# A change to a kernel

A Trainium2 kernel in raw Bass. Each change is traced through the code before it is run; then its result is given, and at the end why.

## The inputs

The reference program's inputs, by name, type and shape:

~~~text
x: float32 [2048, 512]
src: int32 [67584]
dst: int32 [67584]
edge_attr_16: float32 [67584, 16]
edge_weight: float32 [67584]
L0_gnn_Wq: float32 [512, 512]
L0_gnn_bq: float32 [512]
L0_gnn_Wk: float32 [512, 512]
L0_gnn_bk: float32 [512]
L0_gnn_Wv: float32 [512, 512]
L0_gnn_bv: float32 [512]
L0_gnn_Wo: float32 [512, 512]
L0_gnn_bo: float32 [512]
L0_gnn_We: float32 [16, 8]
L0_gnn_be: float32 [8]
L1_gnn_W1: float32 [512, 512]
L1_gnn_b1: float32 [512]
L1_gnn_W2: float32 [512, 512]
L1_gnn_b2: float32 [512]
L1_gnn_W3: float32 [512, 512]
L1_gnn_b3: float32 [512]
L2_gnn_W: float32 [512, 512]
L2_gnn_b: float32 [512]
L3_gnn_weight: float32 [512, 512]
~~~

## The kernel

This version passes the check below. Parts that the changes do not touch are left out, as marked.

~~~python
from contextlib import ExitStack
import numpy as np
import concourse.bass as bass
from concourse import mybir
from concourse.alu_op_type import AluOpType as ALU
F32, F32R, BF16, F16 = mybir.dt.float32, mybir.dt.float32r, mybir.dt.bfloat16, mybir.dt.float16
I32, U32 = mybir.dt.int32, mybir.dt.uint32
ACT = mybir.ActivationFunctionType
AX = mybir.AxisListType
P = 128
N = 2048
D = 512
E = 67584
ED = 16
H = 8
HD = D // H
GN = 64
NT = N // P
KT = D // P
# ... lines 20 to 24 left out
GTILES = NUNIT // P
CPT = GN // GTILES
BATCH = HGRAPH
NBATCH = P // BATCH
EPP = E // P
# ... lines 30 to 37 left out
    def of(self, instruction, by=1):
        instruction.then_inc(self.sem, by)
        self.value += by
        return self, self.value
def wait(engine, *marks):
    for mark in marks:
        if mark is None:
            continue
        if isinstance(mark, list):
            wait(engine, *mark)
            continue
        signals, value = mark
        if signals.seen.get(id(engine), 0) < value:
            engine.wait_ge(signals.sem, value)
            signals.seen[id(engine)] = value
# ... lines 53 to 68 left out
def scales_from_moments(nc, by_dve, by_act, moments, rstd, shift):
    dve, act = nc.vector, nc.scalar
    wait(dve, (by_dve, by_dve.value))
    mark = by_dve.of(dve.tensor_scalar(rstd[:], moments[:, :, 1], LN_EPS, None, ALU.add))
    wait(act, mark)
    mark = by_act.of(act.sqrt(rstd[:], rstd[:]))
    wait(dve, mark)
    mark = by_dve.of(dve.reciprocal(rstd[:], rstd[:]))
    wait(dve, mark)
    return by_dve.of(dve.scalar_tensor_tensor(shift[:], moments[:, :, 0], -1.0, rstd[:], ALU.mult, ALU.mult))
def edge_prep(nc, io, keep):
    pe, dve, act, pool, sp = nc.tensor, nc.vector, nc.scalar, nc.gpsimd, nc.sync
    by_pe, by_dve, by_act, by_pool = (Signals(nc, f"prep_{x}") for x in ("pe", "dve", "act", "pool"))
    with ExitStack() as mem:
# ... lines 83 to 87 left out
        dst_i = sb("dst_i", [P, EPP], I32)
        dst_next = sb("dst_next", [P, EPP], I32)
        step_f = sb("step_f", [P, EPP], F32)
        graph_i = sb("graph_i", [P, EPP], I32)
        class_i = sb("class_i", [P, EPP], I32)
        graph_key = sb("graph_key", [P, EPP], BF16)
        class_key = sb("class_key", [P, EPP], BF16)
        ew = sb("ew", [P, EPP], F32)
        we_diag = sb("we_diag", [P, H, 8], F32)
        be_row = sb("be_row", [P, H], F32)
        attr_t = sb("attr_t", [P, 2, 512], F32)
        iota_hist = sb("iota_hist", [P, GN, 66], BF16)
        graph_hot = sb("graph_hot", [P, 2, NGRAPH, 66], BF16)
        class_hot = sb("class_hot", [P, 2, GN, 66], BF16)
# ... lines 102 to 104 left out
        x_part = sb("x_part", [P, 2, 4, D], F32)
# ... lines 106 to 112 left out
        last = P - 1
# ... lines 114 to 120 left out
        got_we = in_we.of(sp.dma_start(be_row[:], io["L0_gnn_be"].unsqueeze(0).to_broadcast([P, H])), 16)
# ... lines 122 to 125 left out
        in_next.of(sp.dma_start(dst_next[0:last, :], io["dst"][1:1 + last * EPP].rearrange("(p j) -> p j", p=last)), 16)
        got_next = in_next.of(sp.dma_start(dst_next[last:P, 0:EPP - 1], io["dst"][1 + last * EPP:E].unsqueeze(0)), 16)
# ... lines 128 to 133 left out
        nblk8 = EPP // 8
        per = 4
        turned_free, eb_free, attr_t_free = [None, None], [None, None], [None, None]
        turned = {}
        rec_view = io["rec_dram"][0:E, :].rearrange("(p j) f -> p j f", p=P)
        def turn_attr(i0):
            s = i0 // per % 2
            blocks = range(i0, min(i0 + per, nblk8))
# ... lines 142 to 144 left out
            for i in blocks:
                mm = pe.transpose(turn_ps[:, s, (i - i0) * P:(i - i0 + 1) * P], attr[:, i * P:(i + 1) * P], ident[:])
# ... lines 147 to 149 left out
            turned_free[s] = turned[i0] = by_act.of(act.copy(attr_t[:, s, cols], turn_ps[:, s, cols]))
        def edge_bias(i0):
            n = min(8, nblk8 - i0)
            e = (i0 // 8) % 2
            if i0 == 0:
                turn_attr(0)
            wait(pe, got_we, eb_free[e])
            for j0 in range(i0, i0 + n, per):
                s = j0 // per % 2
                turn_attr(j0 + per)
                wait(pe, turned[j0])
                for i in range(j0, min(j0 + per, nblk8)):
                    mm = pe.matmul(eb_ps[:, e, (i - i0) * 64:(i - i0 + 1) * 64], attr_t[:, s, (i - j0) * P:(i - j0 + 1) * P],
                                   we_diag[:].rearrange("p h e -> p (h e)"), start=True, stop=True)
                attr_t_free[s] = by_pe.of(mm)
            wait(dve, attr_t_free[s], got_we)
            eb = eb_ps[:, e, 0:n * 64].rearrange("p (b h e) -> p b e h", h=H, e=8)
            out = rec[:, i0 * 8:(i0 + n) * 8, 3:3 + H].rearrange("p (b e) h -> p b e h", e=8)
            eb_free[e] = by_dve.of(dve.tensor_tensor(out, eb, be_row[:].unsqueeze(1).unsqueeze(1).to_broadcast([P, n, 8, H]), ALU.add))
            wait(sp, eb_free[e], fields_set)
            return out_rec.of(sp.dma_start(rec_view[:, 8 * i0:8 * (i0 + n)], rec[:, 8 * i0:8 * (i0 + n)]), 16)
        made_iota = by_pool.of(pool.iota(iota_hist[:], pattern=[[1, GN], [0, 66]], base=0, channel_multiplier=0, allow_small_or_imprecise_dtypes=True))
# ... lines 172 to 174 left out
        p_i = by_dve.of(dve.tensor_scalar(class_i[:], dst_i[:], GN - 1, None, ALU.bitwise_and))
# ... lines 176 to 180 left out
        def hist_hots(c):
            wait(dve, used[c % 2])
            cols = slice(c * 66, (c + 1) * 66)
            by_dve.of(dve.tensor_tensor(graph_hot[:, c % 2], iota_hist[:, 0:NGRAPH],
                                        graph_key[:, cols].unsqueeze(1).to_broadcast([P, NGRAPH, 66]), ALU.is_equal))
            hots[c] = by_dve.of(dve.tensor_tensor(class_hot[:, c % 2], iota_hist[:],
                                                  class_key[:, cols].unsqueeze(1).to_broadcast([P, GN, 66]), ALU.is_equal))
        hist_hots(0)
        for c in range(EPP // 66):
            if c + 1 < EPP // 66:
                hist_hots(c + 1)
            wait(pe, hots[c])
            for j in range(66):
                mm = pe.matmul(hist_ps[0:NGRAPH, 0:GN], graph_hot[:, c % 2, :, j], class_hot[:, c % 2, :, j],
                               start=c == 0 and j == 0, stop=c == EPP // 66 - 1 and j == 65)
# ... lines 196 to 201 left out
            if c >= 3:
                edge_bias(8 * (c - 3))
        moments = stats[:, 6 * NT:8 * NT].rearrange("p (t two) -> p t two", two=2)
        parts_seen = [0]
        def norm_part():
            i = parts_seen[0]
            parts_seen[0] += 1
            wait(dve, x_got[i])
            for t in range(4 * i, 4 * i + 4):
                mark = by_dve.of(dve.bn_stats(stats[:, 6 * t:6 * t + 6], x_part[:, i % 2, t % 4]))
            if i + 2 < NT // 4:
                wait(sp, mark)
                x_got.append(in_x[i % 2].of(sp.dma_start(x_part[:, i % 2], x_view[:, 4 * i + 8:4 * i + 12, :]), 16))
# ... lines 215 to 224 stand in the diff
        span_i = small_i[0:NGRAPH, 0:GN]
        wait(dve, used[(EPP // 66 - 1) % 2])
        cnt_set = a = by_dve.of(dve.tensor_copy(cnt, hist_ps[0:NGRAPH, 0:GN]))
        by_dve.of(dve.memset(ones, 1.0))
# ... lines 229 to 234 stand in the diff
        wait(pe, a, lowered)
        c0 = by_pe.of(pe.matmul(misc_ps[0:NGRAPH, 0:1], low[0:NGRAPH], row[0:NGRAPH], start=True, stop=True))
        wait(dve, c0)
        a = by_dve.of(dve.tensor_copy(base[:, 0:1], misc_ps[0:NGRAPH, 0:1]))
        wait(dve, a)
        a = by_dve.of(dve.tensor_tensor_scan(end, ones, cnt, base[:, 0:1], ALU.mult, ALU.add))
# ... lines 241 to 259 left out
        a = by_dve.of(dve.tensor_scalar(flag, viol_all, 0.0, None, ALU.is_le))
        b = by_dve.of(dve.tensor_scalar(rounds, span_all, 1.0, -float(E // WHALF), ALU.max, ALU.add))
        wait(dve, a, b)
        a = by_dve.of(dve.tensor_tensor(rounds, rounds, flag, ALU.mult))
# ... lines 264 to 269 stand in the diff
                           start=True, stop=True)
        a = by_pe.of(mm)
        dis1 = keep["dis1"]
        wait(dve, a)
        a = by_dve.of(dve.tensor_scalar(dis1[:], misc_ps[:, 256:256 + NT], 1.0, 1.0, ALU.add, ALU.max))
        wait(act, a)
        a = by_act.of(act.sqrt(dis1[:], dis1[:]))
        wait(dve, a)
        by_dve.of(dve.reciprocal(dis1[:], dis1[:]))
        mask = small[:, 8 * GN:9 * GN]
# ... lines 280 to 285 stand in the diff
                                           pattern=[[0, GTILES], [-HGRAPH, CPT]], channel_multiplier=1))
        wait(pool, m0)
        masked = by_pool.of(pool.affine_select(out=mask, in_=mask, compare_op=ALU.is_ge, fill=0.0, base=HGRAPH - 1,
                                               pattern=[[0, GTILES], [HGRAPH, CPT]], channel_multiplier=-1))
        wait(dve, keep["constants"])
        for z in range(2):
            a = by_dve.of(dve.tensor_copy(graph_of[:, z].rearrange("p (c b) -> p c b", c=CPT),
                                          ident[0:NGRAPH, z * HGRAPH:(z + 1) * HGRAPH].unsqueeze(1).to_broadcast([NGRAPH, CPT, HGRAPH])))
        wait(pe, a, b)
        for z in range(2):
            mm = pe.matmul(misc_ps[:, 8 + z * GN:8 + (z + 1) * GN], graph_of[:, z], first, start=True, stop=True)
        spread = by_pe.of(mm)
        wait(dve, spread, masked)
        for z in range(2):
            a = by_dve.of(dve.tensor_tensor(chosen, misc_ps[:, 8 + z * GN:8 + (z + 1) * GN], mask, ALU.mult))
            wait(dve, a)
            a = by_dve.of(dve.tensor_reduce(start_at[:, :, z:z + 1], chosen.rearrange("p (t c) -> p t c", t=GTILES), axis=AX.X, op=ALU.add))
            wait(dve, a)
# ... lines 304 to 313 stand in the diff
    pool = nc.gpsimd
    with ExitStack() as mem:
        sb = lambda *a: mem.enter_context(nc.sbuf_tensor(*a))
        ps = lambda *a: mem.enter_context(nc.psum_tensor(*a))
        place = keep["x"][:].rearrange("p t d -> p (t d)").bitcast(BF16)
        n_src = 2 * P * BATCH
        room = {
# ... lines 321 to 324 left out
            "eb_parts": sb("eb_parts", [P, 2, PARTS, H + 1, P], BF16),
# ... lines 326 to 328 left out
            "hot_eb": place[:, n_src:n_src + 2 * PARTS * H * NT * BATCH].rearrange("p (z h s g) -> p z h s g", z=2, s=NT, g=BATCH),
# ... lines 330 to 348 left out
        assert nums == list(range(nums[0], nums[0] + len(nums)))
# ... lines 350 to 356 left out
def build_round(nc, io, keep, room, signals, first):
    pe, dve, act, pool, sp = nc.tensor, nc.vector, nc.scalar, nc.gpsimd, nc.sync
    ident, count, bias, starts = keep["ident"], keep["count"], keep["bias"], keep["starts"]
    by_pe, by_dve, by_act, by_pool = (signals[x] for x in ("pe", "dve", "act", "pool"))
# ... lines 361 to 367 left out
    a = by_dve.of(dve.tensor_scalar(idx_f[:], starts[:], float(E), float(FIELDS), ALU.min, ALU.mult))
# ... lines 369 to 371 left out
    records = io["rec_dram"].rearrange("e f -> (e f)").unsqueeze(1)
# ... lines 373 to 384 left out
    def prep_fields(t):
# ... lines 386 to 388 left out
        for f0 in range(0, FIELDS, 4):
# ... lines 390 to 396 left out
            evacuated = turned_free[bank] = by_act.of(act.copy(
                fields[:, f0:f0 + n, :], turn_ps[:, bank, 0:n * P].rearrange("p (f g) -> p f g", f=n)))
    def prep_keys(t):
# ... lines 400 to 408 left out
        parts_done[s] = by_dve.of(dve.scalar_tensor_tensor(keys[:, s, 1], dlocal, float(P), ints[:, 2], ALU.mult, ALU.add))
    def part_copy(t, p):
        s = t % 2
        wait(act, evacuated, residual[0], *parts_free[s])
        copied[0] = by_act.of(act.copy(eb_parts[:, s, p], fields[:, 2:FIELDS, :]))
    def part_residual(t, p):
# ... lines 415 to 417 left out
        wait(dve, copied[0])
# ... lines 419 to 421 left out
    copied, residual = [None], [None]
# ... lines 423 to 426 left out
    def hots(n):
# ... lines 428 to 430 left out
        def key(k, c):
            return keys[:, ts, k, cols].unsqueeze(1).to_broadcast([P, c, BATCH])
# ... lines 433 to 436 left out
        def product(eng, by, p, h0=0, h1=H):
            wide = [P, h1 - h0, NT, BATCH]
            return by.of(eng.tensor_tensor(
                hot_eb[:, s, p * H + h0:p * H + h1], hot_tile[:, s].unsqueeze(1).to_broadcast(wide),
                eb_parts[:, ts, p, 1 + h0:1 + h1, cols].unsqueeze(2).to_broadcast(wide), ALU.mult))
# ... lines 442 to 452 left out
    def products(n, units):
        s = n % 2
        wait(pe, *made[n], *ps_free[s])
        for g in units:
            hs = hot_src[:, s, :, g]
            c = slice(g * CCOLS, (g + 1) * CCOLS)
            pe.matmul(cnt_ps[:, s, c], hs, hot_cnt[:, s, :, g], start=True, stop=True)
            for p in range(PARTS):
                pe.matmul(w_ps[:, s, c], hs, hot_w[:, s, p, :, g], start=p == 0, stop=p == PARTS - 1)
            for p in range(PARTS):
                mm = pe.matmul(bias_ps[:, s, 0:H * NT], hs, hot_eb[:, s, p * H:(p + 1) * H, :, g].rearrange("p h s -> p (h s)"),
                               start=g == 0 and p == 0, stop=g == BATCH - 1 and p == PARTS - 1)
        hot_free[s] = by_pe.of(mm)
    def evacuate(n):
# ... lines 467 to 469 left out
        slab = w_slab[:, z].rearrange("p (c h b) s -> p c b h s", c=4, h=2)[:, n % 4]
        from_w = w_ps[:, s].rearrange("p (b h s) -> p b h s", b=BATCH, h=2)
        slab_done[z] = by_act.of(act.copy(slab, from_w))
        to_count = count[:].rearrange("p s (h b m) -> p b h s m", h=2, m=GN)[:, :, :, :, n]
        from_count = cnt_ps[:, s].rearrange("p (b h s) -> p b h s", b=BATCH, h=2)
        to_bias, from_bias = bias[:, :, n], bias_ps[:, s, 0:H * NT]
        if first:
            by_act.of(act.copy(to_count, from_count))
            ps_free[s] = (by_act.of(act.copy(to_bias, from_bias)),)
# ... lines 479 to 488 left out
    def weight_chunk(m):
# ... lines 490 to 495 left out
        if first:
            wait(act, slab_free[q % 2], new_free[bank])
            turned_free[bank] = by_act.of(act.copy(w_new[:, bank], turn_ps[:, bank]))
# ... lines 499 to 515 left out
    last = GTILES * NBATCH - 1
    for n in range(last + 1):
        t, i = divmod(n, NBATCH)
        if n < last:
# ... lines 520 to 532 left out
        products(n, range(BATCH // 2))
        if n >= 4:
            weight_chunk(n - 4)
        products(n, range(BATCH // 2, BATCH))
# ... lines 537 to 544 left out
def attention(nc, io, keep):
    pe, dve, act, pool, sp = nc.tensor, nc.vector, nc.scalar, nc.gpsimd, nc.sync
    ident, x, rstd, shift = keep["ident"], keep["x"], keep["rstd"], keep["shift"]
    bias = keep["bias"][:].rearrange("p (h t) m -> p h t m", h=H)
    by_pe, by_dve, by_act, by_pool = (Signals(nc, f"att_{n}") for n in ("pe", "dve", "act", "pool"))
    with ExitStack() as mem:
# ... lines 551 to 553 left out
        wk, wv, wo = (sb(f"w{n}_sb", [P, KT, D], F32) for n in "kvo")
        bq_col, bk_col, bv_row, bo_row, got_b = (keep[n] for n in ("bq_col", "bk_col", "bv_row", "bo_row", "got_b"))
        h = sb("h0", [P, 2, D], F32)
        h_t = sb("h0_t", [P, KT, 2 * P], F32)
        q_t = sb("q_t", [P, KT, 2 * P], F32)
        k_t = sb("k_t", [P, KT, 2 * P], F32)
        v = sb("v", [P, 2, 2, D], F32)
        prob = sb("prob", [P, 2, D + GN], F32)
        prob_t = sb("prob_t", [P, 2, D], F32)
        att_t = sb("att_t", [P, KT, P], F32)
        stats = sb("stats1", [P, 8 * NT], F32)
        moments = stats[:, 6 * NT:8 * NT].rearrange("p (t two) -> p t two", two=2)
        row_max, row_sum = sb("row_max", [P, 2, H], F32), sb("row_sum", [P, 2, H], F32)
        proj_ps = ps("proj_ps", [P, 2, 512], F32)
        s_ps = ps("s_ps", [P, 2, 2, H // 2 * GN], F32)
# ... lines 569 to 573 left out
        def load_x(slab):
            x_got[slab] = Signals(nc, f"in_x{slab}").of(sp.dma_start(x[:, 2 * slab:2 * slab + 2, :], x_view[:, 2 * slab:2 * slab + 2, :]), 16)
# ... lines 576 to 581 left out
        for slab in range(2, SLABS):
            load_x(slab)
        scale = float(HD) ** -0.5
        wait(dve, got_b)
        bq_scaled = by_dve.of(dve.tensor_scalar(bq_col[:], bq_col[:], scale, None, ALU.mult))
# ... lines 587 to 593 stand in the diff
        def project(slab):
            nonlocal h_t_free, proj_n
            z = slab % 2
            for j in range(2):
                t = 2 * slab + j
                wait(act, x_got[slab], h_free[j])
                relued = by_act.of(act.activation(h[:, j], x[:, t, :], ACT.Relu, bias=shift[:, t:t + 1], scale=rstd[:, t:t + 1]))
                wait(pool, relued, got_b)
                x_plus[t] = by_pool.of(pool.tensor_tensor(x[:, t, :], x[:, t, :], bo_row[:], ALU.add))
                wait(pe, relued, pt_free[j])
# ... lines 604 to 607 left out
                pt_free[j] = turned = by_act.of(act.copy(h_t[:, :, j * P:(j + 1) * P], pt_ps[:, j].rearrange("p (k n) -> p k n", k=KT)))
                yield
            wait(pe, turned)
            done = []
            for w, n in ((wq, "q"), (wk, "k")):
                for m in range(KT):
# ... lines 614 to 619 left out
                    if n == "q":
                        wait(act, a, qk_free)
                        proj_free[s] = by_act.of(act.activation(q_t[:, m, :], proj_ps[:, s, 0:2 * P], ACT.Identity,
                                                                bias=bq_col[:, m:m + 1], scale=scale))
# ... lines 624 to 626 left out
                    if m == KT - 1:
                        done.append(proj_free[s])
                    yield
            for j in range(2):
# ... lines 631 to 638 left out
                if j == 1:
                    done.append(proj_free[s])
                yield
            slab_done[z] = done
        def scores(slab, j):
            nonlocal qk_free, s_free
            t = 2 * slab + j
            wait(pe, *slab_done[slab % 2], s_free)
            for g in range(2):
                nodes = slice(j * P + g * GN, j * P + (g + 1) * GN)
                for hd in range(H):
                    rows = slice(hd % 2 * HD, (hd % 2 + 1) * HD)
                    mm = pe.matmul(s_ps[g * GN:(g + 1) * GN, hd % 2, j, hd // 2 * GN:(hd // 2 + 1) * GN], q_t[rows, hd // 2, nodes],
                                   k_t[rows, hd // 2, nodes], start=True, stop=True)
            qk_free = by_pe.of(mm)
            p3 = prob[:, j, 0:D].rearrange("p (h m) -> p h m", h=H)
            wide = [P, H, GN]
            wait(dve, qk_free, prob_free[j])
            for odd in range(2):
                a = s_free = by_dve.of(dve.tensor_tensor(
                    p3.rearrange("p (h o) m -> p o h m", o=2)[:, odd], s_ps[:, odd, j].rearrange("p (h m) -> p h m", m=GN),
                    bias.rearrange("p (h o) t m -> p o h t m", o=2)[:, odd, :, t], ALU.add))
            wait(dve, a)
# ... lines 662 to 675 stand in the diff
            nonlocal prob_t_free, att_t_free, proj_n
            t, z = 2 * slab + j, slab % 2
            for odd in range(2):
                wait(pe, prob_done[j], pt_free[odd])
                for i in range(KT):
                    c = i * P + odd * GN
                    mm = pe.transpose(pt_ps[:, odd, i * P:(i + 1) * P], prob[:, j, c:c + P], ident[:])
                a = prob_free[j] = by_pe.of(mm)
                wait(act, a, prob_t_free)
                pt_free[odd] = by_act.of(act.copy(prob_t[:, odd], pt_ps[:, odd]))
                yield
            wait(pe, *pt_free, *av_free)
            for g in range(2):
                rows = slice(g * GN, (g + 1) * GN)
                for hd in range(H):
                    odd = (hd + g) % 2
                    block = (hd - odd) % H // 2
                    if g == 1:
                        block = (hd - 1 - odd) % H // 2
                    mm = pe.matmul(av_ps[hd % 2 * HD:(hd % 2 + 1) * HD, g, hd // 2 * GN:(hd // 2 + 1) * GN],
                                   v[rows, z, j, hd * HD:(hd + 1) * HD],
                                   prob_t[rows, odd, block * P + g * GN:block * P + (g + 1) * GN], start=True, stop=True)
                prob_t_free = v_free[z] = by_pe.of(mm)
                wait(act, prob_t_free, att_t_free)
                av_free[g] = by_act.of(act.copy(att_t[:, :, g * GN:(g + 1) * GN], av_ps[:, g, 0:KT * GN].rearrange("p (k n) -> p k n", k=KT)))
# ... lines 701 to 703 left out
            wait(pe, *av_free, proj_free[s], in_w["o"])
# ... lines 705 to 712 left out
            by_dve.of(dve.bn_aggr(moments[:, t, :], stats[:, 6 * t:6 * t + 6]))
            wait(sp, proj_free[s])
            stored[0] = out_x.of(sp.dma_start(io["x_dram"][t * P:(t + 1) * P, :], x[:, t, :]), 16)
            yield
        out_x, stored = Signals(nc, "out_x0"), [None]
        for _ in project(0):
            pass
        count = keep["count"]
        for t in range(NT):
            diag = count[:, t, t * P:(t + 1) * P]
            by_dve.of(dve.tensor_tensor(diag, diag, ident[:], ALU.add))
# ... lines 724 to 735 stand in the diff
            for _ in range(3):
                next(ending)
                next(following, None)
        next(ending)
        scales_from_moments(nc, by_dve, by_act, moments, rstd, shift)
        wait(sp, stored[0])
        nc.all_engine_barrier()
def graph_layers(nc, io, keep):
    pe, dve, act, pool, sp = nc.tensor, nc.vector, nc.scalar, nc.gpsimd, nc.sync
    ident, count = keep["ident"], keep["count"]
    by_pe, by_dve, by_act, by_pool = (Signals(nc, f"gcn_{n}") for n in ("pe", "dve", "act", "pool"))
    GROUPS, PER = 4, NT // 4
    COLS = PER * P
    with ExitStack() as mem:
        sb = lambda *a: mem.enter_context(nc.sbuf_tensor(*a))
        ps = lambda *a: mem.enter_context(nc.psum_tensor(*a))
        g = sb("g", [P, NT, 2, D], F32R)
        h_t = sb("h_gcn_t", [P, KT, N], F32)
        split = sb("split", [P, 3, KT * D], F32R)
        dis_row = sb("dis_row", [P, N], F32)
        tiles = sb("tiles", [P, PER, D], F32)
        h = sb("h_gcn", [P, 2, D], F32)
        dis1, dis2 = keep["dis1"], sb("dis2", [P, NT], F32)
        b_col = sb("b_col", [P, 2, KT], F32)
        b_row = sb("b_row", [P, D], F32)
        stats = sb("stats2", [P, 8 * PER], F32)
        rstd, shift = sb("rstd1", [P, PER], F32), sb("shift1", [P, PER], F32)
        banks = ps("banks", [P, 8, 512], F32)
        turn_ps, prod_ps, agg_ps = banks[:, 0:2], banks[:, 2:4], banks[:, 4:8]
        chunk = split[:, 0].rearrange("p (r c) -> p r c", r=4)
# ... lines 766 to 769 left out
        in_x, out_x = ([Signals(nc, f"{n}_x1_{i}") for i in range(PER)] for n in ("in", "out"))
        turn_free, prod_free, agg_free = [None] * 2, [None] * 2, [None] * PER
        chunk_free = [None] * 4
        tile_free = [[] for _ in range(PER)]
        h_free = [None, None]
        w_free = h_t_free = g_free = scales_free = None
        stored = [None] * NT
        x_got = [None] * PER
        def load_weights(name):
            for b in range(PER):
                wait(sp, *tile_free[b])
            return in_w.of(sp.dma_start(tiles[:], weight_view(io[name])), 16)
        def split_weights(k, got, place=tiles):
            wait(act, got, w_free)
            a = by_act.of(act.copy(w_parts[:, 0, k], place[:, k]))
# ... lines 785 to 788 left out
        def split_turned_weights(o, got):
# ... lines 790 to 793 left out
            turned = by_pe.of(mm)
            source = turn_ps[:, bank].rearrange("p (i o) -> p i o", i=KT)
            hi, lo = (w_parts[:, z, :, o * P:(o + 1) * P] for z in range(2))
            wait(act, turned, w_free)
            a = by_act.of(act.copy(hi, source))
            wait(dve, a)
            turn_free[bank] = by_dve.of(dve.tensor_tensor(lo, source, hi.bitcast(F32), ALU.subtract))
            tile_free[o] = [turned]
            return turn_free[bank]
        def load_x(t, b):
            wait(sp, stored[t], *tile_free[b])
            x_got[b] = in_x[b].of(sp.dma_start(tiles[:, b], x_view[:, t, :]), 16)
        def norm_scales(first, ready):
            slots = slice(first, first + len(ready))
            moments = stats[:, 6 * PER:].rearrange("p (t two) -> p t two", two=2)
            for b, mark in zip(range(first, PER), ready):
                wait(dve, mark)
                a = by_dve.of(dve.bn_stats(stats[:, 6 * b:6 * b + 6], tiles[:, b]))
            wait(dve, a)
            for b in range(slots.start, slots.stop):
                a = by_dve.of(dve.bn_aggr(moments[:, b], stats[:, 6 * b:6 * b + 6]))
            wait(dve, a, scales_free)
            a = by_dve.of(dve.tensor_scalar(rstd[:, slots], moments[:, slots, 1], LN_EPS, None, ALU.add))
            wait(act, a)
            a = by_act.of(act.sqrt(rstd[:, slots], rstd[:, slots]))
            wait(dve, a)
            a = by_dve.of(dve.reciprocal(rstd[:, slots], rstd[:, slots]))
            wait(dve, a)
            return by_dve.of(dve.scalar_tensor_tensor(shift[:, slots], moments[:, slots, 0], -1.0, rstd[:, slots], ALU.mult, ALU.mult))
        def relu_tile(b, normed, rstd_col=None, shift_col=None):
            nonlocal scales_free
            if rstd_col is None:
                rstd_col, shift_col = rstd[:, b:b + 1], shift[:, b:b + 1]
            wait(act, normed, h_free[b % 2])
            a = scales_free = by_act.of(act.activation(h[:, b % 2], tiles[:, b], ACT.Relu, bias=shift_col, scale=rstd_col))
            tile_free[b] = tile_free[b] + [a]
            return a
        def turn_tile(t, relued, by_graph):
# ... lines 832 to 838 left out
            if by_graph:
                for k in range(KT):
                    out = h_t[:, k].rearrange("p (v b) -> p v b", b=NGRAPH)[:, :, 2 * t:2 * t + 2]
                    a = by_act.of(act.copy(out, source[:, k].rearrange("p (b v) -> p v b", b=2)))
            else:
                a = by_act.of(act.copy(h_t[:, :, t * P:(t + 1) * P], source))
# ... lines 845 to 847 left out
        def split_h(t, h_ready):
            nonlocal split_n, h_t_free
            s = split_n % 2
            split_n += 1
            hi, lo = h_parts[:, s, 0], h_parts[:, s, 1]
            source = h_t[:, :, t * P:(t + 1) * P]
            wait(act, h_ready, chunk_free[2 * s], chunk_free[2 * s + 1])
            a = by_act.of(act.copy(hi, source))
# ... lines 856 to 862 stand in the diff
            wait(pe, split_done, w_ready, prod_free[s])
            passes = [(hi, k, 0) for k in range(KT)] + [(hi, k, 1) for k in range(KT)] + [(lo, k, 0) for k in range(KT)]
            for n, (part, k, z) in enumerate(passes):
# ... lines 866 to 871 stand in the diff
                done = by_dve.of(dve.tensor_tensor(result, result, bias_row, ALU.add))
            wait(act, done, g_free)
            hi, lo = g[:, t, 0], g[:, t, 1]
            if scale is None:
                a = by_act.of(act.copy(hi, result))
                wait(dve, a)
                b = by_dve.of(dve.tensor_tensor(lo, result, hi.bitcast(F32), ALU.subtract))
            else:
                a = by_act.of(act.activation(hi, result, ACT.Copy, scale=scale[:, t:t + 1]))
                wait(dve, a)
# ... lines 882 to 909 stand in the diff
                done = []
                for b in range(4):
                    if i == 0:
                        wait(pe, agg_free[b])
                    block = slice(b * P, (b + 1) * P)
                    for z in range(2):
                        lhs, rhs = (g[:, i, z, block], chunk[:, n % 4]) if turned else (chunk[:, n % 4, block], g[:, i, z])
                        mm = pe.matmul(agg_ps[:, b], lhs, rhs, start=i == 0 and z == 0, stop=i == NT - 1 and z == 1)
# ... lines 918 to 923 stand in the diff
                    f()
        for b in range(2):
            load_x(b, b)
        w_place = h_t[:, :, N - D:N]
        got = in_w.of(sp.dma_start(w_place, weight_view(io["L1_gnn_W1"])), 16)
        for b in range(2, PER):
            load_x(b, b)
        w_ready = [split_weights(k, got, w_place) for k in range(KT)]
        h_t_free = w_ready[-1]
        for b in range(PER):
# ... lines 934 to 937 left out
        got_b = in_b.of(sp.dma_start(b_row[:], io["L1_gnn_b3"].unsqueeze(0).to_broadcast([P, D])), 16)
        pair_relued = {}
        def relu_pair(pair):
            first = pair % 2 * 2
            for b in range(first, first + 2):
                t = 2 * pair + b - first
                tile_free[b] = []
                pair_relued[t] = relu_tile(b, x_got[b], keep["rstd"][:, t:t + 1], keep["shift"][:, t:t + 1])
# ... lines 946 to 950 left out
        h_ready = turn_pair(0)
        relu_pair(1)
        for c in range(GROUPS):
            for b in range(PER):
                t = c * PER + b
                mm = pe.matmul(agg_ps[:, c, b * P:(b + 1) * P], dis1[:, t:t + 1].to_broadcast([P, P]), ident[:], start=True, stop=True)
            a = by_pe.of(mm)
            wait(act, a)
            agg_free[c] = by_act.of(act.copy(dis_row[:, c * COLS:(c + 1) * COLS], agg_ps[:, c]))
        dis_row_set = agg_free[GROUPS - 1]
        h_ready += turn_pair(1)
        relu_pair(2)
        def pair_ahead(t):
            pair = t // 2 + 2
            if t % 2 == 0 and pair < NT // 2:
# ... lines 966 to 972 stand in the diff
            a = by_dve.of(dve.tensor_reduce(dis2[:, i:i + 1], count[:, i], axis=AX.X, op=ALU.add))
            if i == NT - 1:
                wait(act, a)
                a = by_act.of(act.sqrt(dis2[:], dis2[:]))
                wait(dve, a)
                dis2_done = by_dve.of(dve.reciprocal(dis2[:], dis2[:]))
        dis2_done = None
        def next_weights(split_one, after):
            w_ready.clear()
            aside = {(0, 1 + k): [lambda k=k: w_ready.append(split_one(k, staged[0]))] for k in range(KT)}
            aside[0, 5] = [after]
            return aside
        for layer in range(2):
            marks = [None] * GROUPS
            def to_h_t(c, done):
                cols = slice(c * COLS, (c + 1) * COLS)
                for k in range(KT):
                    wait(dve, done[k], h_t_free, dis_row_set)
                    wait(act, got_b)
                    agg_free[k] = by_dve.of(dve.tensor_tensor(h_t[:, k, cols], agg_ps[:, k], dis_row[:, cols], ALU.mult))
                    wait(act, agg_free[k])
                    marks[c] = by_act.of(act.activation(h_t[:, k, cols], h_t[:, k, cols], ACT.Relu, bias=b_col[:, layer, k:k + 1]))
            def stage():
                staged[0] = load_weights("L1_gnn_W3" if layer == 0 else "L2_gnn_W")
            aside = next_weights(split_weights, stage)
# ... lines 998 to 1005 stand in the diff
            def finish(c, done):
                ready = []
                for b in range(PER):
                    t = c * PER + b
                    mark = finish_tile(t, b, done[b])
                    ready.append(mark)
                    wait(sp, mark)
                    stored[t] = out_x[b].of(sp.dma_start(x_view[:, t, :], tiles[:, b]), 16)
                    tile_free[b] = [stored[t]]
                normed[0] = norm_scales(0, ready)
            def relu(b):
                relued[b] = relu_tile(b, normed[0])
            def turn(c, b):
                h_ready[c * PER + b] = turn_tile(c * PER + b, relued[b], by_graph)
            def load_group(c):
                for b in range(PER):
                    load_x(c * PER + b, b)
            aside = next_weights(split_one, lambda: load_group(0))
            for c in range(1, GROUPS):
                for b in range(PER):
# ... lines 1026 to 1042 stand in the diff
        wait(act, dis2_done)
# ... lines 1044 to 1050 stand in the diff
            a = by_act.of(act.activation(agg_ps[:, b], agg_ps[:, b], ACT.Relu, scale=dis2[:, t:t + 1]))
# ... lines 1052 to 1058 stand in the diff
        raw_got, raw_free = {}, {i: chunk_read[i] for i in range(NT)}
        def load_raw(n):
            half, q = divmod(n, NT)
            wait(sp, raw_free[q])
# ... lines 1063 to 1066 left out
        relu_last(0)
        for b in range(PER):
            if b + 1 < PER:
                relu_last(b + 1)
            last(b)
        wait(act, *h_free)
        g_ready = products([h_ready[-1]] * NT, w_ready, None, None)
        x_all = h_t[:].rearrange("p k n -> p (k n)").rearrange("p (t d) -> p t d", d=D)
        in_x_all = Signals(nc, "in_x_all")
        wait(sp, h_t_free, *stored)
        x_all_got = in_x_all.of(sp.dma_start(x_all, x_view), 16)
        part = split[:].rearrange("p s (z c) -> p s z c", z=2)
        part_free = [[chunk_free[0], chunk_free[2], w_free]] * 3
        part_ready = {}
        def split_raw(n):
# ... lines 1082 to 1085 left out
            a = by_act.of(act.copy(part[:, s, 0], raw[:, q]))
# ... lines 1087 to 1094 left out
        outs = [Signals(nc, f"out_y{i}") for i in range(PER)]
        y_free = [tile_free[b] for b in range(PER)]
        out_view = io["out"].rearrange("(t p) d -> p t d", p=P)
        for n in range(2 * NT):
            half, q = divmod(n, NT)
            split_raw(n + 2)
            wait(pe, part_ready[n], g_ready[q])
            for b in range(8):
# ... lines 1103 to 1109 left out
                if q == NT - 1:
                    t = half * 8 + b
                    slot = t % PER
# ... lines 1113 to 1117 left out
        for slot in range(PER):
# ... lines 1119 to 1122 left out
def program(nc, io):
# ... lines 1124 to 1126 left out
    io["x_dram"] = nc.dram_tensor("x_dram", [N, D], F32, kind="Internal").ap()
    with ExitStack() as mem:
        sb = lambda *a: mem.enter_context(nc.sbuf_tensor(*a))
        keep = {
# ... lines 1131 to 1133 left out
            "rstd": sb("rstd0", [P, NT], F32),
            "shift": sb("shift0", [P, NT], F32),
            "dis1": sb("dis1", [P, NT], F32),
        }
        keep["count"] = sb("count", [P, NT, N], F16)
        with ExitStack() as edges:
# ... lines 1140 to 1144 left out
            keep["bias"] = build("bias", [P, H * NT, GN], F32)
            keep["x"] = build("x_sb", [P, NT, D], F32)
            keep["wq"] = build("wq_sb", [P, KT, D], F32)
            keep["got_wq"] = Signals(nc, "in_wq").of(nc.sync.dma_start(keep["wq"][:], weight_view(io["L0_gnn_Wq"])), 16)
            keep["bq_col"], keep["bk_col"] = build("bq_col", [P, KT], F32), build("bk_col", [P, KT], F32)
            keep["bv_row"], keep["bo_row"] = build("bv_row", [P, D], F32), build("bo_row", [P, D], F32)
# ... lines 1151 to 1154 left out
            for n in "vo":
                keep["got_b"] = in_b.of(nc.sync.dma_start(keep[f"b{n}_row"][:], io[f"L0_gnn_b{n}"].unsqueeze(0).to_broadcast([P, D])), 16)
# ... lines 1157 to 1159 left out
def kernel(**inputs):
# ... lines 1161 to 1168 left out
    io["out"] = nc.dram_tensor("out_x", [N, D], F32, kind="ExternalOutput").ap()
# ... lines 1170 to 1172 left out
~~~

## The check

Each version is built for the chip and then run in the instruction-level simulator with its race detector on. The run must end, and the outputs must be finite and agree with the reference within bounds. A version can fail by a data race, a semaphore race, a deadlock, NaN or inf, wrong values, a read of memory that it has not written, or a refusal by the build. The simulator fills memory that was never written with NaN and refuses most reads of bytes that still belong to an earlier tile.

## Change 1, to the kernel above

~~~diff
--- before.py
+++ after.py
@@ -215,10 +215,6 @@
             wait(dve, mark)
             for t in range(4 * i, 4 * i + 4):
                 by_dve.of(dve.bn_aggr(moments[:, t, :], stats[:, 6 * t:6 * t + 6]))
-        def norm_scales():
-            while parts_seen[0] < NT // 4:
-                norm_part()
-            scales_from_moments(nc, by_dve, by_act, moments, keep["rstd"], keep["shift"])
         cnt, ones, base, end, first = (small[0:NGRAPH, i * GN:(i + 1) * GN] for i in range(5))
         low = small[:, 6 * GN:6 * GN + NGRAPH]
         row, viol, flag, rounds, span_max, viol_all, span_all = (small[:, 7 * GN + i:7 * GN + i + 1] for i in range(7))
@@ -229,6 +225,8 @@
         b = by_dve.of(dve.memset(low, 1.0))
         wait(dve, a, b)
         a = by_dve.of(dve.tensor_reduce(row[0:NGRAPH], cnt, axis=AX.X, op=ALU.add))
+        edge_bias(40)
+        norm_part()
         wait(pool, b)
         lowered = by_pool.of(pool.affine_select(out=low[0:NGRAPH], in_=low[0:NGRAPH], compare_op=ALU.is_gt, fill=0.0, base=0,
                                                 pattern=[[1, NGRAPH]], channel_multiplier=-1))
@@ -264,6 +262,8 @@
         b = by_dve.of(dve.tensor_scalar(first, first, flag[0:NGRAPH], None, ALU.mult))
         wait(dve, a, b)
         keep["rounds_set"] = by_dve.of(dve.tensor_scalar(keep["rounds"][0:1, :], rounds[0:1], float(E // WHALF), None, ALU.add))
+        edge_bias(48)
+        norm_part()
         wait(pe, b, cnt_set, keep["constants"])
         for z in range(2):
             mm = pe.matmul(misc_ps[z * GN:(z + 1) * GN, 256:256 + NT], cnt, ident[0:NGRAPH, 0:NGRAPH].rearrange("g (t z) -> g z t", z=2)[:, z],
@@ -280,6 +280,8 @@
         chosen = small[:, 9 * GN:10 * GN]
         start_at = keep["starts"][:].rearrange("p (t z) -> p t z", z=2)
         graph_of = small[0:NGRAPH, 11 * GN:11 * GN + 2 * P].rearrange("p (z n) -> p z n", z=2)
+        edge_bias(56)
+        norm_part()
         m0 = by_pool.of(pool.memset(mask, 1.0))
         wait(pool, m0)
         m0 = by_pool.of(pool.affine_select(out=mask, in_=mask, compare_op=ALU.is_ge, fill=0.0, base=0,
@@ -304,10 +306,9 @@
         padded = by_dve.of(dve.memset(pad[:], -1.0))
         wait(sp, padded)
         out_rec.of(sp.dma_start(io["rec_dram"][E:E + WHALF, :].rearrange("e f -> (e f)").unsqueeze(0), pad[:]), 16)
-        for i0 in range(8 * (EPP // 66 - 3), nblk8, 8):
-            stored = edge_bias(i0)
-            norm_part()
-        norm_scales()
+        stored = edge_bias(64)
+        norm_part()
+        scales_from_moments(nc, by_dve, by_act, moments, keep["rstd"], keep["shift"])
         wait(sp, stored)
         nc.all_engine_barrier()
 def build_matrices(nc, io, keep):
@@ -587,7 +588,7 @@
         wait(act, bq_scaled)
         h_t_free = att_t_free = prob_t_free = qk_free = s_free = None
         h_free, proj_free, prob_free, v_free = ([None, None] for _ in range(4))
-        pt_free, prob_done, av_free = ([None, None] for _ in range(3))
+        pt_free, prob_done, av_free, lowered = ([None, None] for _ in range(4))
         proj_n = 0
         slab_done = [[], []]
         x_plus = {}
@@ -662,14 +663,18 @@
             a = by_dve.of(dve.tensor_reduce(row_max[:, j], p3, axis=AX.X, op=ALU.max))
             wait(dve, a)
             a = by_dve.of(dve.tensor_tensor(p3, p3, row_max[:, j].unsqueeze(2).to_broadcast(wide), ALU.subtract))
-            wait(act, a)
-            a = by_act.of(act.activation(prob[:, j, 0:D], prob[:, j, 0:D], ACT.Exp))
-            wait(dve, a)
+            lowered[j] = a
+        def exponentials(j):
+            wait(act, lowered[j])
+            lowered[j] = by_act.of(act.activation(prob[:, j, 0:D], prob[:, j, 0:D], ACT.Exp))
+        def probabilities(j):
+            p3 = prob[:, j, 0:D].rearrange("p (h m) -> p h m", h=H)
+            wait(dve, lowered[j])
             a = by_dve.of(dve.tensor_reduce(row_sum[:, j], p3, axis=AX.X, op=ALU.add))
             wait(dve, a)
             a = by_dve.of(dve.reciprocal(row_sum[:, j], row_sum[:, j]))
             wait(dve, a)
-            a = by_dve.of(dve.tensor_tensor(p3, p3, row_sum[:, j].unsqueeze(2).to_broadcast(wide), ALU.mult))
+            a = by_dve.of(dve.tensor_tensor(p3, p3, row_sum[:, j].unsqueeze(2).to_broadcast([P, H, GN]), ALU.mult))
             wait(dve, a)
             prob_done[j] = by_dve.of(dve.tensor_copy(prob[:, j, D:D + GN], prob[:, j, 0:GN]))
         def mix(slab, j):
@@ -724,12 +729,19 @@
         ending = iter(())
         for slab in range(SLABS):
             following = project(slab + 1) if slab + 1 < SLABS else iter(())
-            scores(slab, 0)
             next(ending, None)
             next(following, None)
+            scores(slab, 0)
+            next(following, None)
             scores(slab, 1)
-            for _ in range(5):
-                next(following, None)
+            next(following, None)
+            exponentials(0)
+            next(following, None)
+            exponentials(1)
+            probabilities(0)
+            next(following, None)
+            probabilities(1)
+            next(following, None)
             for _ in mix(slab, 0):
                 next(following, None)
             ending = mix(slab, 1)
@@ -856,7 +868,7 @@
             wait(dve, a)
             h_t_free = by_dve.of(dve.tensor_tensor(lo, source, hi.bitcast(F32), ALU.subtract))
             return s, h_t_free
-        def product(t, h_split, w_ready, scale, bias_row):
+        def product(t, h_split, w_ready, scale, bias_row, meanwhile=lambda: None):
             nonlocal w_free
             s, split_done = h_split
             hi, lo = h_parts[:, s, 0], h_parts[:, s, 1]
@@ -866,6 +878,7 @@
                 mm = pe.matmul(prod_ps[:, s], part[:, k], w_parts[:, z, k], start=n == 0, stop=n == len(passes) - 1)
             done = by_pe.of(mm)
             w_free = chunk_free[2 * s] = chunk_free[2 * s + 1] = done
+            meanwhile()
             result = prod_ps[:, s]
             if bias_row is not None:
                 wait(dve, done)
@@ -882,28 +895,30 @@
                 b = by_dve.of(dve.scalar_tensor_tensor(lo, result, scale[:, t:t + 1], hi.bitcast(F32), ALU.mult, ALU.subtract))
             prod_free[s] = b
             return b
-        def products(h_ready, w_ready, scale, bias_row, before=lambda t: None):
-            ready, ahead = [], None
+        def products(h_ready, w_ready, scale, bias_row, before=lambda t: None, early=(), following=lambda: None):
+            ready, splits = [], list(early)
             for t in range(NT + 1):
                 if t < NT:
                     before(t)
-                    following = split_h(t, h_ready[t])
+                    if t >= len(early):
+                        splits.append(split_h(t, h_ready[t]))
                 if t > 0:
-                    ready.append(product(t - 1, ahead, w_ready, scale, bias_row))
-                ahead = following
+                    ready.append(product(t - 1, splits[t - 1], w_ready, scale, bias_row, *([following] if t == NT else [])))
             return ready
         chunk_read = [None] * NT
-        def sums(g_ready, turned, finish, aside):
+        steps = [(c, i) for c in range(GROUPS) for i in range(NT)]
+        copied = {}
+        def copy_chunk(n):
+            if n < len(steps):
+                c, i = steps[n]
+                wait(dve, chunk_free[n % 4])
+                copied[n] = chunk_read[i] = by_dve.of(dve.tensor_copy(chunk[:, n % 4], count[:, i, c * COLS:(c + 1) * COLS]))
+        def first_chunks():
+            copy_chunk(0)
+            copy_chunk(1)
+        def sums(g_ready, turned, finish, aside, split_next=lambda t: None):
             nonlocal g_free
-            steps = [(c, i) for c in range(GROUPS) for i in range(NT)]
-            copied = {}
-            def copy_chunk(n):
-                if n < len(steps):
-                    c, i = steps[n]
-                    wait(dve, chunk_free[n % 4])
-                    copied[n] = chunk_read[i] = by_dve.of(dve.tensor_copy(chunk[:, n % 4], count[:, i, c * COLS:(c + 1) * COLS]))
-            for n in range(3):
-                copy_chunk(n)
+            copy_chunk(2)
             for n, (c, i) in enumerate(steps):
                 copy_chunk(n + 3)
                 wait(pe, copied[n], g_ready[i])
@@ -918,6 +933,10 @@
                     if i == NT - 1 or b == 3:
                         done.append(by_pe.of(mm))
                 chunk_free[n % 4] = g_free = done[-1]
+                if c == GROUPS - 1 and i == NT - 3:
+                    split_next(0)
+                if c == GROUPS - 1 and i == NT - 1:
+                    split_next(1)
                 if i == NT - 1:
                     finish(c, done)
                 for f in aside.get((c, i), ()):
@@ -966,7 +985,7 @@
                 h_ready.extend(turn_pair(pair))
             if t % 2 == 1 and pair + 1 < NT // 2:
                 relu_pair(pair + 1)
-        g_ready = products(h_ready, w_ready, dis1, None, pair_ahead)
+        g_ready = products(h_ready, w_ready, dis1, None, pair_ahead, following=first_chunks)
         staged = [load_weights("L1_gnn_W2")]
         def sum_out(i):
             nonlocal dis2_done
@@ -998,8 +1017,9 @@
             if layer == 0:
                 for i in range(NT):
                     aside[1 + i // 6, 1 + i % 6 * 2] = [lambda i=i: sum_out(i)]
-            sums(g_ready, True, to_h_t, aside)
-            g_ready = products([marks[t // PER] for t in range(NT)], w_ready, dis1, None)
+            early = []
+            sums(g_ready, True, to_h_t, aside, lambda t: early.append(split_h(t, marks[0])))
+            g_ready = products([marks[t // PER] for t in range(NT)], w_ready, dis1, None, early=early, following=first_chunks)
         def sums_into_x(g_ready, split_one, finish_tile, by_graph):
             h_ready = [None] * NT
             relued, normed = {}, [None]
@@ -1026,17 +1046,18 @@
                     aside[c, 3 + 2 * b] = [lambda b=b: relu(b)]
                     aside[c, 4 + 2 * b] = [lambda c=c, b=b: turn(c - 1, b)]
                 aside[c, 10].append(lambda c=c: load_group(c))
-            sums(g_ready, False, finish, aside)
+            early = []
+            sums(g_ready, False, finish, aside, lambda t: by_graph or early.append(split_h(t, h_ready[t])))
             def last(b):
                 turn(GROUPS - 1, b)
-            return h_ready, last, relu
+            return h_ready, last, relu, early
         def finish_layer1(t, b, done):
             wait(pool, x_got[b], got_b)
             a = by_pool.of(pool.tensor_tensor(tiles[:, b], tiles[:, b], b_row[:], ALU.add))
             wait(dve, done, a)
             agg_free[b] = by_dve.of(dve.scalar_tensor_tensor(tiles[:, b], agg_ps[:, b], dis1[:, t:t + 1], tiles[:, b], ALU.mult, ALU.add))
             return agg_free[b]
-        h_ready, last, relu_last = sums_into_x(g_ready, split_turned_weights, finish_layer1, False)
+        h_ready, last, relu_last, early = sums_into_x(g_ready, split_turned_weights, finish_layer1, False)
         wait(sp, agg_free[PER - 1])
         got_b = in_b.of(sp.dma_start(b_row[:], io["L2_gnn_b"].unsqueeze(0).to_broadcast([P, D])), 16)
         wait(dve, got_b)
@@ -1044,7 +1065,7 @@
         def last_ahead(t):
             if t < 2 * PER:
                 relu_last(t // 2) if t % 2 == 0 else last(t // 2)
-        g_ready = products(h_ready, w_ready, dis2, b_row[:], last_ahead)
+        g_ready = products(h_ready, w_ready, dis2, b_row[:], last_ahead, early, first_chunks)
         staged[0] = load_weights("L3_gnn_weight")
         def finish_layer2(t, b, done):
             wait(act, done)
@@ -1052,7 +1073,7 @@
             wait(dve, a, x_got[b])
             agg_free[b] = by_dve.of(dve.tensor_tensor(tiles[:, b], tiles[:, b], agg_ps[:, b], ALU.add))
             return agg_free[b]
-        h_ready, last, relu_last = sums_into_x(g_ready, split_weights, finish_layer2, True)
+        h_ready, last, relu_last, early = sums_into_x(g_ready, split_weights, finish_layer2, True)
         HALF = N // 2
         raw = count[:].rearrange("p t n -> p (t n)").bitcast(F32).rearrange("p (r c) -> p r c", c=HALF)
         in_raw = [Signals(nc, f"in_raw{i}") for i in range(NT)]
~~~

### Trace

1. Hunks in order.
- `norm_scales` is removed, and its call becomes a direct `scales_from_moments`.
- `edge_bias(40)`, `(48)`, `(56)` and `(64)`, each followed by `norm_part()`, are spread through the tail of `edge_prep`. They touch `eb_ps`, `turn_ps`, `attr_t`, `rec`, `stats`, `x_part` and `out_rec`.
- Attention gains a `lowered` list. The softmax is cut into `scores`, `exponentials` and `probabilities`, and the loop is reordered (`prob`, `row_sum`, `s_ps`, `q_t`).
- `product` gains `meanwhile`. `products` gains `early` and `following`.
- `copy_chunk`, `steps` and `copied` move out of `sums`, and `first_chunks` copies chunks 0 and 1.
- `sums` calls `split_next` at (3,13) and (3,15). The callers pass and unpack `early`.

2. Is the set of edge blocks still complete? EPP = 67584/128 = 528, nblk8 = 66 and EPP//66 = 8. The histogram loop does c = 3..7, which is i0 = 0..32. The old tail was range(40, 66, 8) = 40, 48, 56, 64, and the new calls are the same four. The banks are e = 1, 0, 1, 0, continuing after 32 (e = 0), and each call waits `eb_free[e]`. The last call has n = 2 and does `turn_attr(68)`, whose block range is empty, exactly as the old last call did.

3. Does dropping the `while parts_seen[0] < NT // 4` loop lose a part? NT//4 = 4. The old tail called `norm_part` four times unconditionally, so the while loop could only find 4. The new code also calls it four times, i = 0..3. Parts 0 and 1 issue the loads of parts 2 and 3 after `wait(sp, mark)`. `scales_from_moments` opens with `wait(dve, (by_dve, by_dve.value))`, which covers the last `bn_aggr`.

4. Do inserted calls spoil `a` or `b` in the surrounding code? Both helpers assign their own locals (`mm`, `mark`, `eb`), never the outer `a` or `b`. After `edge_bias(40)`, `wait(pool, b)` still means the memset of `low`, and `wait(pe, a, lowered)` still means the reduce into `row`. After 48, `wait(pe, b, cnt_set, ...)` has b = the `first` product. After 56, the later `wait(pe, a, b)` takes a from the new `graph_of` copies. The `misc_ps` readers on DVE keep their `wait(dve, c0)`, `wait(dve, a)` and `wait(dve, spread, masked)`. The PSUM declarations (within lines 106 to 112) are left out, so the bank neighbours of `misc_ps` cannot be read. The printed code treats `eb_ps` and `misc_ps` as separate tensors.

5. Final store: `stored = edge_bias(64)` comes after the pad DMA on `out_rec`. Its value is the sum of all increments of 16, so `wait(sp, stored)` needs every transfer complete. The Trainium skill's DMA page says that only the full count means landed, and this is the full count.

6. Can any new order deadlock? Every `wait` names a mark already returned by an issued instruction, so each queue waits only on instructions issued earlier in program text. No cycle can form from reordering. The remaining danger is a mark that is stale or None.

7. Attention names: `pt_free, prob_done, av_free, lowered` unpacks four lists from range(4). `exponentials` and `probabilities` only assign items, so no nonlocal is missing. `probabilities` rebuilds `p3` and spells out `[P, H, GN]`.

8. Is `q_t` overwritten too early? It has one copy. `project(slab+1)` yields twice for j = 0, 1 and only at its third `next` writes `q_t` under `wait(act, a, qk_free)`. New order: next 1, scores 0, next 2, scores 1, next 3. At next 3, `qk_free` is the mark of scores(slab, 1), so both halves are read first. The total before `mix` is six `next(following)`, the old 1 + 5. Thus `slab_done` of the next slab is set at the same place as before.

9. `s_ps[:, odd]` is 2 × 256 fp32 = 2 KiB, so j = 0 and j = 1 share a bank. Does PE writing j = 1 meet DVE reading j = 0? `wait(pe, *slab_done[...], s_free)` has the second add of j = 0, so no. The bias add for j = 1 has PE as producer through `qk_free`.

10. `prob[:, j]` chain: subtract (DVE) → `wait(act, lowered[j])` → Exp → `wait(dve, lowered[j])` → sum, reciprocal, multiply, copy with waits between → `prob_done[j]`. `probabilities(0)` and `(1)` are issued before `mix(slab, 0)` and `mix(slab, 1)`, so the transposes wait on this slab's marks. The next slab's add waits `prob_free[j]`; for j = 1 the transposes are in the first two trips of `ending`, already issued. `row_max` and `row_sum` are indexed by j, and each rewrite follows DVE waits on the earlier reader.

11. `next(ending, None)` now stands before scores 0. It and the following `next(following)` keep their mutual order, so `proj_n` alternation is unchanged, and `scores` never uses `proj_ps`.

12. Chunk slots: `chunk` is `split[:, 0]` in four pieces of 512. `split_h` slot s waits `chunk_free[2s]` and `chunk_free[2s+1]`, so slot 0 covers chunks 0 and 1, and slot 1 covers chunks 2 and 3. (The line defining `h_parts` is left out; these waits show the map.) Sixteen splits per products call keep `split_n` even at its start, early ones included.

13. `first_chunks` in product(15): s = 1. It is called after `chunk_free[2] = chunk_free[3] = done`. It copies into chunks 0 and 1 after waiting `chunk_free[0]` and `[1]`, the mark of product 14, the last reader of slot 0. `sums` then does chunk 2, waiting on product 15. Trip n = 0 issues chunk 3; n = 30 issues 33; n = 60 issues 63; n = 61 to 63 issue none. Does the shared `copied` give a stale mark? Entries 0 and 1 come from the new `first_chunks`, 2 and above from this call, all before their `wait(pe, copied[n], ...)`.

14. Early splits: n = 61 is (3,13) and uses chunk 1; chunk 0 was last used at 60. `chunk_free[n % 4]` is assigned before `split_next(0)`, so slot 0 waits steps 60 and 61. `split_next(1)` at n = 63 waits chunks 2 and 3 of steps 62 and 63. The pending chunks 62 and 63 sit in slots 2 and 3, not touched by the first split.

15. Is the split source ready? In the layer loop tiles 0 and 1 are columns 0..255 of `h_t`, written by `to_h_t(0)`, and `marks[0]` is its last ACT mark. `to_h_t(3)` writes columns 1536 and up and waits the updated `h_t_free`. In `sums_into_x`, `turn(0, b)` runs at (1, 4 + 2b), so `h_ready[0]` and `[1]` exist. With `by_graph` True, `by_graph or ...` skips the split, which is right because there every tile's columns depend on the last turn.

16. `products` with early of length 2: t = 1 runs product 0 and sets `chunk_free[0]` and `[1]`; t = 2 runs split 2 into slot 0, waiting it, then product 1. `last_ahead` fills `h_ready[12..15]` at t = 1, 3, 5, 7, before splits 12 to 15. Both callers unpack four values. The last `products` call passes no `following`, so no chunk copy reads `count` after `chunk_read` seeds `raw_free`, and the split area is left to `part_free`.

17. Weighing: the riskiest new access is the DVE copy into chunks 0 and 1 while product 15 still runs. It is closed by `wait(dve, chunk_free[n % 4])` holding product 14's mark. Next is the early split beside the last sums, closed by `wait(act, h_ready, chunk_free[2 * s], chunk_free[2 * s + 1])`. No fault was found in the printed lines; the forecast is that the version passes.

Verdict before the run: it passes the check (chance of passing: 91 in 100).

### Result

The version passed the check.

## Why change 1 passed

A near version failed with a data race:

~~~text
RaceCondition: Single-core race (core 0)
WRITE(q_t) without proper synchronization with prior op READ(q_t) which is PE instruction #8254, but this WRITE is only synchronized with PE instructions through #8253.
Prior Instruction I-20107 :  PE Matmult wait:S[att_dve]>=25 out=[dt.float32@s_ps_set+256:[[1024, 64], [1, 64]]] in=[dt.float32@k_t_set+128:[[1024, 64], [1, 64]], dt.float32@q_t_set+128:[[1024, 64], [1, 64]]] start_tensor_calc=True stop_tensor_calc=True tile_size=(64, 64) tile_position=(0, 0) 
[cut]
~~~

From that version to this one:

~~~diff
--- before.py
+++ after.py
@@ -732,9 +732,9 @@
             next(ending, None)
             next(following, None)
-            next(following, None)
             scores(slab, 0)
             next(following, None)
+            scores(slab, 1)
+            next(following, None)
             exponentials(0)
-            scores(slab, 1)
             next(following, None)
             exponentials(1)
~~~

The easiest place to break is the single copy of `q_t`. `project(slab + 1)` yields twice for `j` 0 and 1. Its third `next` writes `q_t[:, 0]` by ACT after `wait(act, a, qk_free)`, and that mark is only what has been assigned when the line is issued. In the passing loop the order is `next`, `scores(slab, 0)`, `next`, `scores(slab, 1)`, `next`. So `qk_free` is already the mark of the last matmul of `scores(slab, 1)`, and both halves of the slab have been read.

The near version had two `next(following, None)` before `scores(slab, 0)` and a third before `scores(slab, 1)`. The third took the `qk_free` of `scores(slab, 0)`. The message names a read of `q_t_set+128` with output `s_ps_set+256`: `j` = 1, `g` = 0, head 0, the first matmul of `scores(slab, 1)`, PE #8254. The write was synchronized only through #8253, likely the projection matmul issued just before. Even in queue order the scores for `j` = 1 would have been meant to read values that the next slab overwrites.

The rule, from the code and the message: a mark protects only readers issued before it is taken, so the overwrite must be issued after the last reader.

The trace in hindsight. The forecast was right. Step 8 decided it: it counted the two yields before `q_t` is written, placed the third `next` after `scores(slab, 1)`, and found six calls before `mix`, which recounts as six. Step 17 ranked the chunk copy as riskiest, yet the near version broke at `q_t`; step 8 had closed that place. Step 12 took the `h_parts` map from waits because its line is left out, and step 4 could not see the PSUM declarations; the pass shows no fault there in the simulator, and nothing about a chip.

To carry over. When steps of a generator are interleaved with readers of a single-buffered tensor, count the yields to the step that overwrites it. Check that the free mark it takes is already that of the last reader.
